# A change to a kernel

A Trainium2 kernel in Tile. Each change is traced through the code before it is run; then its result is given, and at the end why.

## The inputs

From the reference program:

~~~python
kernel_name = 'mk_macaron_d4_jaxref_r8_4f9ed2'
~~~

The reference program's inputs, by name, type and shape:

~~~text
L0_attn_x: float32 [4, 256, 256]
L0_attn_w_qkv: float32 [256, 768]
L0_attn_w_out: float32 [256, 256]
L0_attn_ln_scale: float32 [16]
L0_attn_ln_bias: float32 [16]
L0_ffn_lut: float32 [16]
L0_ffn_gate_idx: int32 [688, 256]
L0_ffn_up_idx: int32 [688, 256]
L0_ffn_down_idx: int32 [256, 688]
L1_attn_freqs: float32 [256, 32, 2]
L1_attn_wq_w: float32 [2048, 256]
L1_attn_wq_b: float32 [2048]
L1_attn_wkv_a_w: float32 [64, 256]
L1_attn_wkv_b_w: float32 [4096, 64]
L1_attn_norm_w: float32 [64]
L1_attn_out_w: float32 [256, 2048]
L1_attn_out_b: float32 [256]
L1_ffn_W_router: float32 [256, 8]
L1_ffn_We_gate: float32 [8, 256, 176]
L1_ffn_We_up: float32 [8, 256, 176]
L1_ffn_We_down: float32 [8, 176, 256]
L1_ffn_Ws_gate: float32 [256, 352]
L1_ffn_Ws_up: float32 [256, 352]
L1_ffn_Ws_down: float32 [352, 256]
L2_attn_Wq: float32 [256, 2048]
L2_attn_Wk: float32 [256, 2048]
L2_attn_Wv: float32 [256, 2048]
L2_attn_Wa: float32 [256, 16]
L2_attn_ba: float32 [16]
L2_attn_Wb: float32 [256, 16]
L2_attn_bb: float32 [16]
L2_attn_Wg: float32 [256, 2048]
L2_attn_Wo: float32 [2048, 256]
L2_attn_qcw: float32 [2048, 4]
L2_attn_qcb: float32 [2048]
L2_attn_kcw: float32 [2048, 4]
L2_attn_kcb: float32 [2048]
L2_attn_vcw: float32 [2048, 4]
L2_attn_vcb: float32 [2048]
L2_attn_ln_w: float32 [128]
L2_attn_ln_b: float32 [128]
L2_ffn_gate_w: float32 [64, 256]
L2_ffn_gate_up_proj: float32 [64, 256, 192]
L2_ffn_down_proj: float32 [64, 96, 256]
L2_ffn_shared_gate_w: float32 [192, 256]
L2_ffn_shared_up_w: float32 [192, 256]
L2_ffn_shared_down_w: float32 [256, 192]
L3_attn_wq: float32 [256, 256]
L3_attn_wk: float32 [256, 64]
L3_attn_wv: float32 [256, 64]
L3_attn_wo: float32 [256, 256]
L3_attn_wiq: float32 [256, 16]
L3_attn_wik: float32 [256, 16]
L3_attn_cwa: float32 [16]
L3_attn_cwb: float32 [16]
L3_ffn_w_up_q: int32 [1024, 256]
L3_ffn_w_up_scale: float32 [1024, 4]
L3_ffn_b_up: float32 [1024]
L3_ffn_w_up_lora_a: float32 [256, 16]
L3_ffn_w_up_lora_b: float32 [16, 1024]
L3_ffn_w_down_q: int32 [256, 1024]
L3_ffn_w_down_scale: float32 [256, 16]
L3_ffn_b_down: float32 [256]
L3_ffn_w_down_lora_a: float32 [1024, 16]
L3_ffn_w_down_lora_b: float32 [16, 256]
~~~

## The kernel

This version passes the check below. Parts that the changes do not touch are left out, as marked.

~~~python
from contextlib import ExitStack, contextmanager
from types import SimpleNamespace
import numpy as np
import concourse.bass as bass
import concourse.tile as tile
from concourse import mybir
F32 = mybir.dt.float32
I32 = mybir.dt.int32
U32 = mybir.dt.uint32
AF = mybir.ActivationFunctionType
ALU = mybir.AluOpType
AX = mybir.AxisListType
PSUM = bass.MemoryType.PSUM
DRAM = bass.MemoryType.DRAM
P = 128
B, S, D = 4, 256, 256
T = B * S
NT = T // P
KC = D // P
HALF = 512
SLOT = 4096
NEG = -1.0e30
def _constants():
    parts, at, n = [], {}, 0
    def put(name, a):
        nonlocal n
        a = np.ascontiguousarray(a, dtype=np.float32).reshape(P, -1)
        at[name] = (n, n + a.shape[1])
        parts.append(a)
        n += a.shape[1]
    p = np.arange(P)
    col = np.arange(P)
    put("ident", np.eye(P))
    put("before", (p[:, None] < col[None, :]))
    put("ones", np.ones((P, P)))
    put("iota", np.tile(np.arange(64.0), (P, 1)))
    put("trash", (64 * 64 + p)[:, None])
    tri = np.where(col[None, :] <= p[:, None], 0.0, NEG)
    put("causal", np.concatenate([tri, tri, np.zeros((P, P))], 1))
    pos = np.arange(S, dtype=np.float32).reshape(2, P).T
    inv = (1.0 / 10000.0 ** (np.arange(0, 16, 2, dtype=np.float32) / np.float32(16))).astype(np.float32)
    ang = (pos[:, :, None] * inv).astype(np.float32)
    c, s = np.cos(ang), np.sin(ang)
    put("cos_h", np.concatenate([c, c], 2))
    put("sin_h", np.concatenate([-s, s], 2))
    put("cos_p", np.stack([c, c], 3))
    put("sin_p", np.stack([-s, s], 3))
    blk = (np.arange(2)[None, :, None] * 8 + p[:, None, None] // 16) == np.arange(16)
# ... lines 49 to 61 stand in the diff
class Maker:
    def __init__(self, tc, io, ctx):
        self.tc, self.nc, self.io = tc, tc.nc, io
        nc = self.nc
        pool = lambda name, bufs, **kw: ctx.enter_context(tc.tile_pool(name=name, bufs=bufs, **kw))
        self.const = pool("const", 1)
        self.resid = pool("resid", 1)
        self.turn = 0
        self.ident = self.table(self.const, "ident")
        self.eps5 = self.const.tile([P, 1], F32, name="eps5")
# ... lines 72 to 77 left out
        self.xT = [self.resid.tile([P, KC, HALF], F32, name=f"xT{h}") for h in range(2)]
    def table(self, pool, name):
        a, b = CONST_AT[name]
        t = pool.tile([P, b - a], F32, name=f"t_{name}", bufs=1)
        self.nc.sync.dma_start(out=t, in_=self.io.consts[:, a:b])
        return t
    @contextmanager
    def banks(self, mm, tr, acc):
        assert mm + tr + acc <= 8
        with ExitStack() as ctx:
            pool = lambda name, bufs: ctx.enter_context(self.tc.tile_pool(name=name, bufs=bufs, space=PSUM))
            self.psum, self.pacc = pool("psum", mm), pool("pacc", acc)
            self.ptr = pool("ptr", tr) if tr else None
            yield
    def mm_bank(self):
        return self.psum.tile([P, 512], F32, name="mmb")
    def tr_bank(self):
        if self.ptr is None:
            return self.mm_bank()
        return self.ptr.tile([P, 512], F32, name="trb")
# ... lines 98 to 101 left out
        t = self.wts.tile([P, SLOT], F32, name="slot")
        return t[:, :n]
    def mm(self, out, pairs, **kw):
        last = len(pairs) - 1
        for i, (a, b) in enumerate(pairs):
            self.nc.tensor.matmul(out=out, lhsT=a, rhs=b, start=i == 0, stop=i == last, **kw)
    def tr(self, out, in_):
        n = in_.shape[0]
        self.nc.tensor.transpose(out, in_, self.ident[:n, :n])
    def copy(self, out, in_):
        self.turn ^= 1
        if self.turn:
            self.nc.vector.tensor_copy(out, in_)
        else:
            self.nc.scalar.copy(out, in_)
    def xk(self, k, t):
        return self.xT[t // 4][:, k, (t % 4) * P : (t % 4 + 1) * P]
    def row_bcast(self, pool, ap, n, name):
        t = pool.tile([P, n], F32, name=name)
        self.nc.sync.dma_start(out=t, in_=ap.partition_broadcast(P))
        return t
    def norm(self, keep=None):
        nc, tc = self.nc, self.tc
        with tc.tile_pool(name="norm", bufs=2) as wk:
            mv = wk.tile([P, NT, 2], F32, name="mv")
            for t in range(NT):
                st = wk.tile([P, 6], F32, name="st")
                nc.vector.bn_stats(st, self.x[t])
                nc.vector.bn_aggr(mv[:, t, :], st)
            sd = wk.tile([P, NT], F32, name="sd")
            nc.scalar.activation(sd, mv[:, :, 1], AF.Sqrt, bias=self.eps5)
            rs = wk.tile([P, NT], F32, name="rs")
            nc.vector.reciprocal(rs, sd)
            for t in range(NT):
                xn = keep[t] if keep is not None else wk.tile([P, D], F32, name="xn", bufs=3)
                nc.vector.tensor_scalar(xn, self.x[t], mv[:, t, 0:1], rs[:, t : t + 1], ALU.subtract, ALU.mult)
                tb = self.tr_bank()
                for k in range(KC):
                    self.tr(tb[:, k * P : (k + 1) * P], xn[:, k * P : (k + 1) * P])
                self.copy(
                    self.xT[t // 4][:, :, (t % 4) * P : (t % 4 + 1) * P],
                    tb[:, : KC * P].rearrange("p (k t) -> p k t", k=KC),
                )
    def gated(self, wk, half, wg, wu, sizes, name):
        nc = self.nc
        h = wk.tile([P, len(sizes), HALF], F32, name=name)
        for f, n in enumerate(sizes):
            g, u = self.mm_bank(), self.mm_bank()
            self.mm(g[:n], [(wg(k, f), self.xT[half][:, k, :]) for k in range(KC)])
            self.mm(u[:n], [(wu(k, f), self.xT[half][:, k, :]) for k in range(KC)])
            sg = wk.tile([P, HALF], F32, name="sg")
            nc.scalar.activation(sg[:n], g[:n], AF.Silu)
            nc.vector.tensor_tensor(h[:n, f, :], sg[:n], u[:n], ALU.mult)
# ... lines 155 to 174 stand in the diff
    s = m.slot(2 * 688 * 2)
    w.g = s[:, : 2 * 688].rearrange("p (k o) -> p k o", k=2)
    w.u = s[:, 2 * 688 :].rearrange("p (k o) -> p k o", k=2)
    s = m.slot(2 * 768 + 2 * 256 + 6 * 256)
    w.qkv = s[:, : 2 * 768].rearrange("p (k o) -> p k o", k=2)
    w.o = s[:, 2 * 768 : 2 * 1024].rearrange("p (k o) -> p k o", k=2)
    w.d = s[:, 2 * 1024 :].rearrange("p (f o) -> p f o", f=6)
    with m.tc.tile_pool(name="l0w", bufs=1) as wk:
        lut = m.row_bcast(wk, io.L0_ffn_lut, 16, "lut")
        idx = []
        for name in ("gate", "up"):
# ... lines 186 to 190 left out
            idx.append(t.rearrange("p c d -> p (c d)"))
        t = wk.tile([P, 2, 688], I32, name="idx_down")
        nc.sync.dma_start(out=t, in_=io.L0_ffn_down_idx.rearrange("(c p) d -> p c d", p=P))
        idx.append(t.rearrange("p c d -> p (c d)"))
        nc.sync.dma_start(out=w.qkv, in_=io.L0_attn_w_qkv.rearrange("(k p) o -> p k o", p=P))
        nc.sync.dma_start(out=w.o, in_=io.L0_attn_w_out.rearrange("(k p) o -> p k o", p=P))
        nat = []
        for n, t in enumerate(idx):
            width = t.shape[1]
            a = wk.tile([P, width], F32, name=f"nat{n}")
            for c in range(16):
# ... lines 202 to 204 left out
                e = wk.tile([P, 1536], F32, name="one", bufs=2)
                nc.vector.tensor_scalar(e[:, :width], t, float(c), lut[:, c : c + 1], ALU.is_equal, ALU.mult)
                nc.vector.tensor_tensor(a, a, e[:, :width], ALU.add)
            nat.append(a)
        for a, out in ((nat[0], w.g), (nat[1], w.u)):
            a = a.rearrange("p (c d) -> p c d", c=6)
            for k in range(KC):
                for c0, n in ((0, 4), (4, 2)):
                    tb = m.tr_bank()
                    for c in range(c0, c0 + n):
                        r = P if c < 5 else 48
                        m.tr(tb[:, (c - c0) * P : (c - c0) * P + r], a[:r, c, k * P : (k + 1) * P])
# ... lines 217 to 219 left out
        for f in range(6):
            r = P if f < 5 else 48
            tb = m.tr_bank()
            for c in range(2):
                m.tr(tb[:r, c * P : (c + 1) * P], a[:, c, f * P : f * P + r])
            m.copy(w.d[:r, f, :], tb[:r, :256])
    return w
def l0_ffn(m, w):
    m.norm()
    sizes = [P] * 5 + [48]
    with m.tc.tile_pool(name="l0f", bufs=2) as wk:
        for half in range(2):
# ... lines 232 to 242 left out
def l0_attn(m, w):
    nc, io = m.nc, m.io
    m.norm()
    with m.tc.tile_pool(name="l0a", bufs=2) as wk:
        sc = m.row_bcast(wk, io.L0_attn_ln_scale, 16, "sc")
        bi = m.row_bcast(wk, io.L0_attn_ln_bias, 16, "bi")
        cos, sin = (m.table(wk, n).rearrange("p (i d) -> p i d", i=2) for n in ("cos_h", "sin_h"))
        heads = lambda a: a.unsqueeze(1).to_broadcast([P, 32, 16])
        dims = lambda a: a.unsqueeze(2).to_broadcast([P, 32, 16])
        for b in range(B):
            qT = wk.tile([P, 4, S], F32, name="qT")
            kT = wk.tile([P, 4, S], F32, name="kT")
            v1 = [wk.tile([P, 16, 17], F32, name=f"v1_{i}") for i in range(2)]
            for i in range(2):
                t = 2 * b + i
                qk, v = m.mm_bank(), m.mm_bank()
                m.mm(qk, [(m.xk(k, t), w.qkv[:, k, :512]) for k in range(KC)])
                m.mm(v[:, :256], [(m.xk(k, t), w.qkv[:, k, 512:]) for k in range(KC)])
# ... lines 261 to 267 left out
                for a, z in ((0, 8), (8, 0)):
                    nc.vector.tensor_tensor(
                        sw[:, :, a : a + 8], raw[:, :, z : z + 8],
                        sin[:, i, a : a + 8].unsqueeze(1).to_broadcast([P, 32, 8]), ALU.mult,
                    )
                nc.vector.tensor_tensor(r, r, sw, ALU.add)
                mean = wk.tile([P, 32], F32, name="mean")
                nc.vector.tensor_reduce(mean, r, AX.X, ALU.add)
                nc.vector.tensor_scalar(mean, mean, 1.0 / 16, None, ALU.mult)
                nc.vector.tensor_tensor(r, r, dims(mean), ALU.subtract)
                sq = wk.tile([P, 32, 16], F32, name="sq")
                nc.scalar.activation(sq, r, AF.Square)
                var = wk.tile([P, 32], F32, name="var")
                nc.vector.tensor_reduce(var, sq, AX.X, ALU.add)
                sd = wk.tile([P, 32], F32, name="sd")
                nc.scalar.activation(sd, var, AF.Sqrt, bias=m.eps5, scale=1.0 / 16)
# ... lines 284 to 287 left out
                pad = wk.tile([P, 32, 32], F32, name="pad")
                nc.gpsimd.memset(pad[:, :, 16:], 0.0)
                nc.vector.tensor_tensor(pad[:, :, :16], r, heads(bi), ALU.add)
                pad = pad.rearrange("p h d -> p (h d)")
                for n, out in ((0, qT), (1, kT)):
                    tb = m.tr_bank()
                    for g in range(4):
                        m.tr(tb[:, g * P : (g + 1) * P], pad[:, (n * 4 + g) * P : (n * 4 + g + 1) * P])
                    m.copy(out[:, :, i * P : (i + 1) * P], tb.rearrange("p (g t) -> p g t", g=4))
            outs = [m.acc_bank() for _ in range(2)]
            for h in range(16):
                g, rows = h // 4, slice(32 * (h % 4), 32 * (h % 4) + 16)
                s = m.mm_bank()
                kh, qh = kT[rows, g, :], qT[rows, g, :]
# ... lines 302 to 331 left out
def router(m, wk, wr, experts, keep):
# ... lines 333 to 336 left out
    wide = lambda a: a.unsqueeze(2).to_broadcast([P, NT, experts])
# ... lines 338 to 351 left out
    at = wk.tile([P, NT, keep], F32, name="r_at")
# ... lines 353 to 355 left out
    nc, io = m.nc, m.io
# ... lines 357 to 373 left out
def l1_ffn(m, w):
    nc = m.nc
    m.norm()
    with m.tc.tile_pool(name="l1f", bufs=2) as wk:
        val, at = router(m, wk, w.r, 8, 2)
# ... lines 379 to 385 left out
        for half in range(2):
# ... lines 387 to 418 left out
def l1_attn_weights(m):
    nc, io = m.nc, m.io
# ... lines 421 to 430 left out
    with m.tc.tile_pool(name="l1w", bufs=2) as wk:
# ... lines 432 to 504 left out
def l1_attn(m, w):
    nc = m.nc
    m.norm()
    scale = float(np.float32(1.0) / np.sqrt(np.float32(128)))
    with m.tc.tile_pool(name="l1a", bufs=2) as wk:
# ... lines 510 to 513 left out
        for t in range(NT):
# ... lines 515 to 518 left out
            sq = wk.tile([P, 64], F32, name="sq")
# ... lines 520 to 522 left out
        nc.scalar.activation(sd, ss, AF.Sqrt, bias=m.eps6, scale=1.0 / 64)
# ... lines 524 to 530 left out
        for b in range(B):
            half, at = b // 2, (b % 2) * S
            v = [wk.tile([P, 2048], F32, name=f"v{i}") for i in range(2)]
            for i in range(2):
                t = 2 * b + i
                for c in range(4):
                    vp = m.mm_bank()
# ... lines 538 to 585 left out
def l2_ffn_weights(m):
    nc, io = m.nc, m.io
# ... lines 588 to 592 left out
    with m.tc.tile_pool(name="l2w", bufs=1) as wk:
# ... lines 594 to 615 left out
def l2_ffn(m, w):
    nc, io = m.nc, m.io
    E, K, CAP = 64, 6, 64
    with ExitStack() as ctx:
        pool = lambda name, bufs, **kw: ctx.enter_context(m.tc.tile_pool(name=name, bufs=bufs, **kw))
        one = pool("l2f1", 1)
# ... lines 622 to 626 left out
        m.norm(keep=xn)
        iota, trash = m.table(one, "iota"), m.table(one, "trash")
        place = one.tile([P, NT, E], F32, name="place")
        wt = one.tile([P, NT, K], F32, name="wt")
        rows = one.tile([P, NT * K], I32, name="rows")
        with m.tc.tile_pool(name="l2r", bufs=1) as wk:
            val, at = router(m, wk, w.r, E, K)
# ... lines 634 to 636 left out
            for k in range(K):
# ... lines 638 to 641 left out
                else:
                    nc.vector.tensor_tensor(sel, sel, eq, ALU.add)
                eqs.append(eq)
            before, ones = m.table(wk, "before"), m.table(wk, "ones")
# ... lines 646 to 648 left out
            for t in range(NT):
                m.mm(cnt[:, t * E : (t + 1) * E], [(before, sel[:, t, :]), (ones, run)])
                if t + 1 < NT:
                    nxt = wk.tile([P, E], F32, name="run", bufs=2)
                    nc.vector.tensor_tensor(nxt, run, sel[:, t, :], ALU.add)
                    run = nxt
            nc.vector.scalar_tensor_tensor(
                place, cnt.rearrange("p (t e) -> p t e", t=NT), 1.0, sel, ALU.add, ALU.mult
            )
            nc.vector.tensor_scalar(place, place, -1.0, None, ALU.add)
            pk = wk.tile([P, NT, K], F32, name="pk")
            for k in range(K):
                pr = wk.tile([P, NT, E], F32, name="pr", bufs=2)
                nc.vector.tensor_tensor(pr, eqs[k], place, ALU.mult)
                nc.vector.tensor_reduce(pk[:, :, k], pr, AX.X, ALU.add)
            kept = wk.tile([P, NT, K], F32, name="kept")
            nc.vector.tensor_scalar(kept, pk, float(CAP), None, ALU.is_lt)
            nc.vector.tensor_tensor(wt, val[:, :, :K], kept, ALU.mult)
            row = wk.tile([P, NT, K], F32, name="row")
            nc.vector.scalar_tensor_tensor(row, at, float(CAP), pk, ALU.mult, ALU.add)
            nc.vector.tensor_scalar(row, row, trash, None, ALU.subtract)
            nc.vector.tensor_tensor(row, row, kept, ALU.mult)
            nc.vector.tensor_scalar(row, row, trash, None, ALU.add)
            nc.vector.tensor_copy(rows, row.rearrange("p t k -> p (t k)"))
        wk = pool("l2f", 2)
        y = [one.tile([P, D], F32, name=f"y{t}") for t in range(NT)]
        for g in range(8):
# ... lines 676 to 685 left out
            acc = [m.acc_bank() for _ in range(KC)]
            for t in range(NT):
                hot = wk.tile([P, 8, CAP], F32, name="hot", bufs=3)
                nc.vector.tensor_tensor(
                    hot, place[:, t, 8 * g : 8 * g + 8].unsqueeze(2).to_broadcast([P, 8, CAP]),
                    iota.unsqueeze(1).to_broadcast([P, 8, CAP]), ALU.is_equal,
# ... lines 692 to 700 left out
            for q in range(2):
# ... lines 702 to 711 left out
                nc.scalar.activation(sg, hp[:, :, 0, :], AF.Silu)
# ... lines 713 to 724 left out
        for half in range(2):
            cols = lambda f: slice(f * 96, f * 96 + 96)
# ... lines 727 to 731 left out
        for t in range(NT):
            for k in range(K):
                got = wk.tile([P, D], F32, name="got", bufs=6)
                nc.gpsimd.indirect_dma_start(
                    out=got, out_offset=None, in_=eo,
                    in_offset=bass.IndirectOffsetOnAxis(ap=rows[:, t * K + k : t * K + k + 1], axis=0),
                )
                nc.vector.scalar_tensor_tensor(y[t], got, wt[:, t, k : k + 1], y[t], ALU.mult, ALU.add)
            m.add_to_x(t, y[t], 0.5)
def l2_attn_weights(m):
    nc, io = m.nc, m.io
    w = SimpleNamespace()
    w.ab = m.small.tile([P, KC, 32], F32, name="l2_ab")
    w.ba = m.small.tile([16, 1], F32, name="l2_ba")
# ... lines 746 to 749 left out
    nc.sync.dma_start(out=w.ba, in_=io.L2_attn_ba.unsqueeze(1))
    w.bb = m.row_bcast(m.small, io.L2_attn_bb, 16, "l2_bb")
    w.ln = m.small.tile([P, 2], F32, name="l2_ln")
    nc.sync.dma_start(out=w.ln[:, 0:1], in_=io.L2_attn_ln_w.unsqueeze(1))
    nc.sync.dma_start(out=w.ln[:, 1:2], in_=io.L2_attn_ln_b.unsqueeze(1))
    nc.vector.tensor_scalar(w.ln, w.ln, 0.5, None, ALU.mult)
    w.conv = m.small.tile([P, 3, 5, 16], F32, name="l2_conv")
    with m.tc.tile_pool(name="l2aw", bufs=1) as wk:
        tb = m.tr_bank()
        for i, n in enumerate("qkv"):
            taps = wk.tile([16, P, 4], F32, name=f"taps{i}")
            nc.sync.dma_start(out=taps, in_=getattr(io, f"L2_attn_{n}cw").rearrange("(h p) j -> h p j", h=16))
            bias = wk.tile([16, P], F32, name=f"bias{i}")
            nc.sync.dma_start(out=bias, in_=getattr(io, f"L2_attn_{n}cb").rearrange("(h p) -> h p", h=16))
            for j in range(5):
                at = (i * 5 + j) * 16
                m.tr(tb[:, at : at + 16], taps[:, :, j] if j < 4 else bias)
        m.copy(w.conv, tb[:, :240].rearrange("p (i j h) -> p i j h", i=3, j=5))
    return w
def l2_attn(m, w):
# ... lines 770 to 775 stand in the diff
        one = pool("l2a1", 1)
# ... lines 777 to 795 stand in the diff
                m.mm(ps[:16], [(w.ab[:, k, :16], m.xT[half][:, k, :]) for k in range(KC)])
                nc.scalar.activation(
                    aT[:, 2 * half : 2 * half + 2].rearrange("h b c t -> h (b c t)"), ps[:16], AF.Sigmoid, bias=w.ba
                )
            ps = m.mm_bank()
            for t in range(NT):
                m.mm(ps[:, t * 16 : t * 16 + 16], [(m.xk(k, t), w.ab[:, k, 16:]) for k in range(KC)])
            nc.vector.tensor_tensor(
                beta, ps[:, : NT * 16].rearrange("p (t h) -> p t h", t=NT),
                w.bb.unsqueeze(1).to_broadcast([P, NT, 16]), ALU.add,
# ... lines 806 to 808 left out
            rec = pre.tile([16, 2, 1024], F32, name="rec")
# ... lines 810 to 812 left out
            d0 = pre.tile([16, B, C], F32, name="d0")
            d1 = pre.tile([16, B, C], F32, name="d1")
            tot = pre.tile([16, B, C], F32, name="tot")
            nc.vector.tensor_copy(d0, aT[:, :, 1, :])
            nc.gpsimd.memset(d0[:, :, 0:1], 0.0)
            nc.gpsimd.memset(d1, 0.0)
            nc.vector.tensor_copy(d1[:, :, 0:1], aT[:, :, 1, 0:1])
            flat = lambda x: x.rearrange("h b t -> h (b t)")
            nc.vector.tensor_tensor_scan(flat(tot), flat(d0), flat(d1), 0.0, ALU.mult, ALU.add)
            second = lambda i: rec[:, :, 512 + 256 * i : 768 + 256 * i].rearrange("h x (b t) -> h x b t", b=2)
            by_half = tot.rearrange("h (x b) t -> h x b t", x=2)
            nc.gpsimd.memset(second(1)[:, :, :, 0:1], 1.0)
            for x in range(2):
                nc.vector.tensor_copy(second(0)[:, x], by_half[:, x])
# ... lines 827 to 922 stand in the diff
                    m.mm(xp[rows(q + 1), c, :], [(lt[rows(q), c, rows(q + 1)], inv[rows(q), 0, c, :])])
            x5 = wk.tile([P, G, 32], F32, name="x5")
            for q in (1, 3):
                nc.scalar.copy(x5[rows(q)], xp[rows(q)])
            for q in range(4):
# ... lines 928 to 933 stand in the diff
                m.mm(ip[rows(1), c, :], [(inv[rows(1), 1, c, :], x5[rows(1), c, :])])
                for q in (0, 2):
                    m.mm(ip[rows(q), c, :], [(x5[rows(q + 1), c, :], inv[rows(q + 1), 1, c, :])])
# ... lines 937 to 974 stand in the diff
                m.mm(ps[:, b], [(full[:, 2 * b, :], r0[:, b, :])])
            nc.scalar.copy(of_chunk(0), ps)
            yield
# ... lines 978 to 991 stand in the diff
                m.mm(ps[:, b], [(full[:, 2 * b + 1, :], r1[:, b, :])])
            nc.vector.tensor_copy(of_chunk(1), ps)
            yield
            op = m.acc_bank().rearrange("p (c d) -> p c d", c=G)
            for c in range(G):
                pairs = [(att[:, c, :], u[:, c, :])]
                if c % 2:
# ... lines 999 to 1008 stand in the diff
        def finish(half, g, wg, wo):
            while done.get((half, g), 0) < 4:
                yield
            o, sd = outs[half, g], sums[half, g]
            nc.scalar.activation(sd, sd, AF.Sqrt, bias=eps, scale=1.0 / P)
            nc.vector.reciprocal(sd, sd)
            for c in range(G):
                t = half * G + c
                z = wk.tile([P, 4, C], F32, name="z")
                nc.gpsimd.tensor_tensor(z, o[:, c], sd[:, c, :].unsqueeze(2).to_broadcast([P, 4, C]), ALU.mult)
                gp = m.mm_bank()
                for i in range(4):
                    m.mm(gp[:, i * C : (i + 1) * C], [(wg[:, k, i * C : (i + 1) * C], m.xk(k, t)) for k in range(KC)])
                th = wk.tile([P, 4 * C], F32, name="th")
                nc.scalar.activation(th, gp, AF.Tanh, scale=0.5)
                yield
                tb = m.tr_bank()
                for i in range(4):
                    m.tr(tb[:, i * C : (i + 1) * C], z[:, i, :])
                zT = wk.tile([P, 4 * C], F32, name="zT")
                nc.scalar.activation(zT, tb, AF.Identity, bias=w.ln[:, 1:2], scale=w.ln[:, 0:1])
                nc.vector.scalar_tensor_tensor(zT, th, 1.0, zT, ALU.add, ALU.mult)
                yield
                res = m.acc_bank()[:, :D]
# ... lines 1033 to 1055 stand in the diff
    s = m.slot(4096)
    w.up = s[:, :2048].rearrange("p (k f) -> p k f", k=KC)
    w.down = s[:, 2048:].rearrange("p (f d) -> p f d", f=8)
    w.ua = m.small.tile([P, KC, 16], F32, name="l3_ua")
    w.ub = m.small.tile([16, 1024], F32, name="l3_ub")
    w.da = m.small.tile([P, 8, 16], F32, name="l3_da")
    w.db = m.small.tile([17, D], F32, name="l3_db")
    w.bu = m.small.tile([P, 8], F32, name="l3_bu")
    nc.sync.dma_start(out=w.ua, in_=io.L3_ffn_w_up_lora_a.rearrange("(k p) r -> p k r", p=P))
    nc.sync.dma_start(out=w.ub, in_=io.L3_ffn_w_up_lora_b)
    nc.sync.dma_start(out=w.da, in_=io.L3_ffn_w_down_lora_a.rearrange("(f p) r -> p f r", p=P))
    nc.sync.dma_start(out=w.db[:16], in_=io.L3_ffn_w_down_lora_b)
    nc.sync.dma_start(out=w.db[16:17], in_=io.L3_ffn_b_down.unsqueeze(0))
    with m.tc.tile_pool(name="l3w", bufs=1) as wk:
        bu = wk.tile([8, P], F32, name="bu")
        nc.sync.dma_start(out=bu, in_=io.L3_ffn_b_up.rearrange("(f p) -> f p", p=P))
        tb = m.tr_bank()
        m.tr(tb[:, :8], bu)
        m.copy(w.bu, tb[:, :8])
        for name, rows, cols in (("up", 8, D), ("down", 2, 1024)):
            q = wk.tile([P, rows * cols // 64, 64], I32, name=f"q_{name}")
            sc = wk.tile([P, rows * cols // 64], F32, name=f"s_{name}")
            a = wk.tile([P, rows * cols // 64, 64], F32, name=f"w_{name}")
            nc.sync.dma_start(
                out=q.rearrange("p (c g) i -> p c (g i)", c=rows),
                in_=getattr(io, f"L3_ffn_w_{name}_q").rearrange("(c p) d -> p c d", p=P),
            )
            nc.sync.dma_start(
                out=sc.rearrange("p (c g) -> p c g", c=rows),
                in_=getattr(io, f"L3_ffn_w_{name}_scale").rearrange("(c p) g -> p c g", p=P),
            )
            nc.vector.scalar_tensor_tensor(
                a, q, -7.5, sc.unsqueeze(2).to_broadcast([P, rows * cols // 64, 64]), ALU.add, ALU.mult
            )
            a = a.rearrange("p (c g) i -> p c (g i)", c=rows)
            if name == "up":
                for k in range(KC):
                    for g in range(2):
                        tb = m.tr_bank()
                        for i in range(4):
                            m.tr(tb[:, i * P : (i + 1) * P], a[:, 4 * g + i, k * P : (k + 1) * P])
                        m.copy(w.up[:, k, g * 512 : (g + 1) * 512], tb)
            else:
                for g in range(4):
                    tb = m.tr_bank()
                    for i in range(4):
                        f, c = 2 * g + i // 2, i % 2
                        m.tr(tb[:, i * P : (i + 1) * P], a[:, c, f * P : (f + 1) * P])
                    m.copy(w.down[:, 2 * g : 2 * g + 2, :], tb.rearrange("p (f d) -> p f d", f=2))
    return w
def l3_ffn(m, w):
    nc = m.nc
    m.norm()
    with m.tc.tile_pool(name="l3f", bufs=2) as wk:
        for half in range(2):
            xh = m.xT[half]
            ps = m.mm_bank()
            m.mm(ps[:16], [(w.ua[:, k, :], xh[:, k, :]) for k in range(KC)])
            low = wk.tile([16, HALF], F32, name="low")
            m.copy(low, ps[:16])
            h = wk.tile([P, 8, HALF], F32, name="h")
            for f in range(8):
                fs = slice(f * P, (f + 1) * P)
                ps = m.mm_bank()
                m.mm(ps, [(w.up[:, k, fs], xh[:, k, :]) for k in range(KC)] + [(w.ub[:, fs], low)])
                nc.scalar.activation(h[:, f, :], ps, AF.Relu, bias=w.bu[:, f : f + 1])
# ... lines 1122 to 1126 left out
            for q in range(4):
                qs = slice(q * P, (q + 1) * P)
# ... lines 1129 to 1131 left out
def l3_attn_weights(m):
    nc, io = m.nc, m.io
    w = SimpleNamespace()
    s = m.slot(768 + 512)
    w.qkv = s[:, :768].rearrange("p (k f) -> p k f", k=KC)
    w.o = s[:, 768:].rearrange("p (k f) -> p k f", k=KC)
    for name, a, b in (("wq", 0, 256), ("wk", 256, 320), ("wv", 320, 384)):
        nc.sync.dma_start(out=w.qkv[:, :, a:b], in_=getattr(io, f"L3_attn_{name}").rearrange("(k p) f -> p k f", p=P))
    nc.sync.dma_start(out=w.o, in_=io.L3_attn_wo.rearrange("(k p) f -> p k f", p=P))
    w.c = m.small.tile([64, 2], F32, name="l3_c")
    for i, n in enumerate("ab"):
        for h in range(4):
            nc.sync.dma_start(out=w.c[16 * h : 16 * h + 16, i : i + 1], in_=getattr(io, f"L3_attn_cw{n}").unsqueeze(1))
    return w
def softmax(m, wk, e, src, scale, name):
    nc = m.nc
    p, g, n = src.shape
    wide = lambda a: a.unsqueeze(2).to_broadcast([p, g, n])
    st = wk.tile([p, g], F32, name=name + "_m")
    nc.vector.tensor_reduce(st, src, AX.X, ALU.max)
    nc.vector.tensor_tensor(e, src, wide(st), ALU.subtract)
    nc.scalar.activation(e, e, AF.Exp, scale=scale)
    sm = wk.tile([p, g], F32, name=name + "_s")
    nc.vector.tensor_reduce(sm, e, AX.X, ALU.add)
    nc.vector.reciprocal(sm, sm)
    nc.vector.tensor_tensor(e, e, wide(sm), ALU.mult)
def l3_attn(m, w):
    nc = m.nc
    m.norm()
    with m.tc.tile_pool(name="l3a1", bufs=1) as one, m.tc.tile_pool(name="l3a", bufs=2) as wk:
        cos, sin = (m.table(one, n).rearrange("p (i d r) -> p i d r", i=2, r=2) for n in ("cos_p", "sin_p"))
        block = m.table(one, "block").rearrange("p (i h s) -> p i h s", i=2, h=8)
        diag = m.table(one, "diag").rearrange("p (h s) -> p h s", h=8)
        cw = one.tile([64, 2, 4], F32, name="cw")
        for i in range(2):
            nc.vector.tensor_scalar(cw[:, i, :], diag[:64, :4, 0], w.c[:, i : i + 1], None, ALU.mult)
        both = one.tile([8, 4], F32, name="both")
        nc.vector.tensor_tensor(both, m.ident[:8, :4], m.ident[:8, 4:8], ALU.add)
        nc.vector.tensor_scalar(both, both, 0.5, None, ALU.mult)
        for b in range(B):
            qT = wk.tile([P, 2, S], F32, name="qT")
            kT = wk.tile([64, S], F32, name="kT")
            rot, raws = [], []
            for i in range(2):
                t = 2 * b + i
                ps = m.mm_bank()
                m.mm(ps[:, :384], [(m.xk(k, t), w.qkv[:, k, :]) for k in range(KC)])
# ... lines 1179 to 1182 left out
                for a in range(2):
                    wide = lambda x: x[:, i, :, a].unsqueeze(1).to_broadcast([P, 20, 8])
# ... lines 1185 to 1204 left out
            wt = wk.tile([P, 2, 4], F32, name="wt")
# ... lines 1206 to 1239 left out
            for i in range(2):
# ... lines 1241 to 1246 left out
                att = wk.tile([P, 16, 16], F32, name="att")
# ... lines 1248 to 1262 left out
def program(tc, io):
    with ExitStack() as ctx:
        m = Maker(tc, io, ctx)
        nc = m.nc
        slots = lambda: tc.tile_pool(name="wts", bufs=6)
        with tc.tile_pool(name="small2", bufs=1) as small2:
            with m.banks(4, 2, 2), slots() as m.wts:
# ... lines 1270 to 1273 left out
                with tc.tile_pool(name="small1", bufs=1) as m.small:
# ... lines 1275 to 1283 left out
            with m.banks(4, 2, 2), slots() as m.wts:
                l2_ffn(m, w)
                with tc.tile_pool(name="small3", bufs=1) as m.small:
# ... lines 1287 to 1296 left out
    io, arrays = SimpleNamespace(), {}
# ... lines 1298 to 1308 left out
    io.consts = give("consts", CONSTS)
    out = nc.dram_tensor("out_0_dram", (B, S, D), F32, kind="ExternalOutput").ap()
    io.out = out.rearrange("b s d -> (b s) d")
# ... lines 1312 to 1319 left out
~~~

## The check

Each version is built for the chip and then run in the instruction-level simulator with its race detector on. The run must end, and the outputs must be finite and agree with the reference within bounds. A version can fail by a data race, a semaphore race, a deadlock, NaN or inf, wrong values, a read of memory that it has not written, or a refusal by the build. The simulator fills memory that was never written with NaN and refuses most reads of bytes that still belong to an earlier tile. Tile gives a tile its slot at its first write; tiles of one tag take their slots in the order in which the code first writes them, while other ready work may be reordered; a deadlock over slots is found when the kernel is built.

## Change 1, to the kernel above

~~~diff
--- before.py
+++ after.py
@@ -49,13 +49,8 @@
     put("block", np.repeat(blk[:, :, None, :], 8, 2))
     put("diag", np.repeat(((p[:, None] // 16) == np.arange(8))[:, :, None], 16, 2))
     put("centre", np.eye(P) - 1.0 / P)
-    put("ident32", np.tile(np.eye(32), (4, 1)))
-    merge = np.zeros((P, 5, 2, 16))
-    for k in range(5):
-        w = 1 << k
-        mate = (p[:, None] % 32 // (2 * w)) == np.arange(16)[None, :] // w
-        odd = ((p // w) % 2 == 1)[:, None]
-        merge[:, k, 0], merge[:, k, 1] = mate & odd, mate & ~odd
+    odd = (p // 16 % 2 == 1)[:, None, None]
+    merge = np.broadcast_to(np.concatenate([odd, ~odd], 1), (P, 2, 16))
     put("merge", merge)
     return np.concatenate(parts, 1), at
 CONSTS, CONST_AT = _constants()
@@ -155,20 +150,23 @@
         return h
     def add_to_x(self, t, got, scale):
         self.nc.vector.scalar_tensor_tensor(self.x[t], got, scale, self.x[t], ALU.mult, ALU.add)
-def staggered(parts, width, apart):
-    parts, live, turn = iter(parts), [], apart
-    more = True
+def turns(parts, width, apart):
+    parts, live, turn, more = iter(parts), [], 0, True
     while more or live:
         if more and len(live) < width and (not live or turn >= apart):
-            part = next(parts, None)
-            more = part is not None
+            new = next(parts, None)
+            more = new is not None
             if more:
-                live.append(part)
+                live.append(new)
                 turn = 0
         turn += 1
         for g in list(live):
             if next(g, live) is live:
                 live.remove(g)
+        yield
+def staggered(parts, width, apart):
+    for _ in turns(parts, width, apart):
+        pass
 def l0_weights(m):
     nc, io = m.nc, m.io
     w = SimpleNamespace()
@@ -770,6 +768,7 @@
     nc, io = m.nc, m.io
     m.norm()
     C, G = P, 4
+    AHEAD = 10
     ident = m.ident
     with ExitStack() as ctx:
         pool = lambda name, bufs, **kw: ctx.enter_context(m.tc.tile_pool(name=name, bufs=bufs, **kw))
@@ -777,19 +776,18 @@
         centre = m.table(one, "centre")
         eps = one.tile([P, 1], F32, name="eps")
         nc.gpsimd.memset(eps, 1e-5 / P)
-        small = m.table(one, "ident32")
-        keep = one.tile([P, 5, 2, G, 16], mybir.dt.uint8, name="keep")
-        spare = [one.tile([P, G, 32], F32, name=f"spare{i}") for i in range(4)]
-        whole = [one.tile([P, G, C], F32, name=f"whole{i}") for i in range(4)]
+        keep = one.tile([P, 2, 32, 16], mybir.dt.uint8, name="keep")
+        tri = [one.tile([P, 1056], F32, name=f"tri{i}") for i in range(2)]
+        whole = [one.tile([P, G, C], F32, name=f"whole{i}") for i in range(3)]
         upper = [one.tile([64, G, 64], F32, name=f"upper{i}") for i in range(2)]
-        for t in spare + whole + upper:
+        for t in tri + whole + upper:
             nc.gpsimd.memset(t, 0.0)
         scr = pool("l2ad", 1, space=DRAM).tile([16, 2, 1024], F32, name="scr")
         beta = one.tile([P, NT, 16], F32, name="beta")
         with m.tc.tile_pool(name="l2a0", bufs=1) as pre:
-            merge = m.table(pre, "merge").rearrange("p (n i j) -> p n i j", n=5, i=2)
-            for c in range(G):
-                nc.gpsimd.tensor_copy(keep[:, :, :, c, :], merge)
+            merge = m.table(pre, "merge").rearrange("p (o j) -> p o j", o=2)
+            nc.gpsimd.tensor_copy(keep, merge.unsqueeze(2).to_broadcast([P, 2, 32, 16]))
+            nc.gpsimd.memset(tri[1].rearrange("p (a b) -> p a b", b=33)[:, :, 0:1], 1.0)
             aT = pre.tile([16, B, 2, C], F32, name="aT")
             for half in range(2):
                 ps = m.mm_bank()
@@ -827,96 +825,109 @@
                 nc.vector.tensor_copy(second(1)[:, x, :, 1:], by_half[:, x, :, : C - 1])
             nc.sync.dma_start(out=scr, in_=rec)
         wk = pool("l2a", 2)
-        def weights(h):
+        rows = lambda q, n=32: slice(q * n, q * n + n)
+        def block(a, n, odd):
+            return a.rearrange("p c (j z i) -> p (c j) z i", z=2, i=n)[:, :, odd, :]
+        def weights(h, which):
             ws = []
-            for n in "qkv":
+            for n in which:
                 t = wk.tile([P, KC, C], F32, name=f"w{n}")
                 nc.sync.dma_start(
                     out=t, in_=getattr(io, f"L2_attn_W{n}")[:, h * C : (h + 1) * C].rearrange("(k p) f -> p k f", p=P)
                 )
                 ws.append(t)
             return ws
-        done = {}
-        outs, sums, turn = {}, {}, [0]
-        def head(h, half, ws):
-            g, unit = h // 4, 2 * h + half
-            xh = m.xT[half]
-            bc = wk.tile([P, 1024], F32, name="bc", bufs=3)
-            nc.sync.dma_start(out=bc, in_=scr[h, half, :].partition_broadcast(P))
-            dg = wk.tile([P, G, C], F32, name="dg")
+        def project(y, i, h, half, wt):
+            ps = m.mm_bank()
+            m.mm(ps, [(wt[:, k, :], m.xT[half][:, k, :]) for k in range(KC)])
+            tap = lambda j: w.conv[:, i, j, h : h + 1]
+            nc.scalar.activation(y, ps, AF.Identity, bias=tap(4), scale=tap(3))
+            ps, yi = (a.rearrange("p (b t) -> p b t", b=2) for a in (ps, y))
+            for j in (2, 1, 0):
+                d = 3 - j
+                nc.vector.scalar_tensor_tensor(
+                    yi[:, :, d:], ps[:, :, : S - d], tap(j), yi[:, :, d:], ALU.mult, ALU.add
+                )
+            nc.scalar.activation(y, y, AF.Silu)
+        done, outs, sums, keys, groups = {}, {}, {}, {}, {}
+        def key(h, half, wt):
+            g, at = h // 4, (half * 4 + h % 4) * G
+            bc = wk.tile([P, 512], F32, name="bca")
+            nc.sync.dma_start(out=bc, in_=scr[h, half, :512].partition_broadcast(P))
+            dg = wk.tile([P, G, C], F32, name="dg", bufs=1)
             nc.gpsimd.tensor_tensor(
                 dg, ident.unsqueeze(1).to_broadcast([P, G, C]),
                 beta[:, half * G : half * G + G, h].unsqueeze(2).to_broadcast([P, G, C]), ALU.mult,
             )
-            inv = wk.tile([P, 2, G, 32], F32, name="inv", bufs=4)
-            nc.gpsimd.tensor_copy(inv.rearrange("p o c t -> p (o c) t"), small.unsqueeze(1).to_broadcast([P, 2 * G, 32]))
-            dec = wk.tile([P, 1 + G * C], F32, name="dec", bufs=3)
+            dec = wk.tile([P, 1 + G * C], F32, name="dec", bufs=AHEAD)
             nc.gpsimd.memset(dec[:, 0:1], 0.0)
-            nc.vector.tensor_tensor_scan(
-                dec[:, 1:], bc[:, :512], dg.rearrange("p c t -> p (c t)"), 0.0, ALU.mult, ALU.add
-            )
-            y = wk.tile([P, 3, 2 * S], F32, name="y", bufs=4)
-            for i in (1, 0, 2):
-                ps = m.mm_bank()
-                m.mm(ps, [(ws[i][:, k, :], xh[:, k, :]) for k in range(KC)])
-                ps = ps.rearrange("p (b t) -> p b t", b=2)
-                pad = wk.tile([P, 2, S + 3], F32, name="pad", bufs=3)
-                nc.gpsimd.memset(pad[:, :, :3], 0.0)
-                tap = lambda j: w.conv[:, i, j, h : h + 1]
-                yi = y[:, i, :].rearrange("p (b t) -> p b t", b=2)
-                nc.scalar.copy(pad[:, :, 3:], ps)
-                nc.scalar.activation(yi, ps, AF.Identity, bias=tap(4), scale=tap(3))
-                for j in range(3):
-                    nc.vector.scalar_tensor_tensor(yi, pad[:, :, j : j + S], tap(j), yi, ALU.mult, ALU.add)
-                nc.scalar.activation(y[:, i, :], y[:, i, :], AF.Silu)
-                yield
-            col = lambda i, c: y[:, i, c * C : (c + 1) * C]
-            kk, kq = (m.mm_bank().rearrange("p (c t) -> p c t", c=G) for _ in range(2))
-            for i, ps in ((1, kk), (0, kq)):
-                for c in range(G):
-                    m.mm(ps[:, c], [(col(1, c), col(i, c))])
-            lt = wk.tile([P, G, C], F32, name="lt", bufs=3)
+            nc.vector.tensor_tensor_scan(dec[:, 1:], bc, dg.rearrange("p c t -> p (c t)"), 0.0, ALU.mult, ALU.add)
+            kT = wk.tile([P, G * C], F32, name="kT", bufs=AHEAD)
+            project(kT, 1, h, half, wt)
+            yield
+            kk = m.mm_bank().rearrange("p (c t) -> p c t", c=G)
+            for c in range(G):
+                m.mm(kk[:, c], [(kT[:, c * C : (c + 1) * C], kT[:, c * C : (c + 1) * C])])
+            lt = wk.tile([P, G, C], F32, name="lt", bufs=AHEAD)
             nc.vector.scalar_tensor_tensor(
                 lt, kk, -1.0, dec[:, : G * C].rearrange("p (c t) -> p c t", c=G), ALU.mult, ALU.mult
             )
-            att = wk.tile([P, G, C], F32, name="att", bufs=4)
-            nc.vector.tensor_tensor(att, kq, dec[:, 1:].rearrange("p (c t) -> p c t", c=G), ALU.mult)
-            yield
-            rows = lambda q, n=32: slice(q * n, q * n + n)
-            lc = wk.tile([P, 2, G, 32], F32, name="lc", bufs=3)
+            keys[h, half] = dec, kT, lt
+            if g not in groups:
+                groups[g] = SimpleNamespace(n=0, lc=wk.tile([P, 32, 32], F32, name="lc"))
             for q in range(4):
-                nc.gpsimd.tensor_copy(lc[rows(q), 1], lt[rows(q), :, rows(q)])
-            nc.vector.transpose(*(lc[:, o].rearrange("p c i -> p (c i)") for o in range(2)))
-            def block(a, n, odd):
-                return a.rearrange("p c (j z i) -> p (c j) z i", z=2, i=n)[:, :, odd, :]
-            def merge(o, n, level, data):
-                nc.vector.copy_predicated(
-                    block(inv[:, o], n, o), keep[:, level, o].rearrange("p c (j i) -> p (c j) i", i=n), data
-                )
-            merge(1, 1, 0, block(lc[:, 1], 1, 1))
-            merge(0, 1, 0, block(lc[:, 0], 1, 0))
-            every = [(c, rows(q)) for c in range(G) for q in range(4)]
-            for level in range(1, 5):
+                nc.gpsimd.tensor_copy(groups[g].lc[rows(q), at : at + G, :], lt[rows(q), :, rows(q)])
+            groups[g].n += 1
+            yield
+        def solve(g):
+            while g not in groups or groups[g].n < 8:
                 yield
-                n = 1 << level
-                part = lambda a, c, r, odd: block(a[r, c : c + 1], n, odd)
-                wide = lambda a: a.rearrange("p c (j i) -> p c j i", i=n)
-                xp = m.mm_bank()[:, :64].rearrange("p (c z) -> p c z", c=G)
-                for c, r in every:
-                    m.mm(wide(xp[r, c : c + 1])[:, 0], [(lc[r, 1, c, :], part(inv[:, 0], c, r, 0))])
-                turn[0] += 1
-                xs = spare[turn[0] % 4]
-                nc.scalar.copy(block(xs, n, 0), xp.rearrange("p c (j i) -> p (c j) i", i=n))
-                yield
-                ip = m.mm_bank()[:, :128].rearrange("p (o c z) -> p o c z", o=2, c=G)
-                for c, r in every:
-                    m.mm(wide(ip[r, 1, c : c + 1])[:, 0], [(xs[r, c, :], part(inv[:, 1], c, r, 1))])
-                for c, r in every:
-                    m.mm(wide(ip[r, 0, c : c + 1])[:, 0], [(inv[r, 1, c, :], part(xs, c, r, 0))])
-                for o in (1, 0):
-                    merge(o, n, level, ip[:, o].rearrange("p c (j i) -> p (c j) i", i=n))
-            yield
-            full, low = whole[unit % 4], upper[unit % 2]
+            r = groups[g]
+            low, out = tri
+            nc.vector.transpose(low[:, :1024], r.lc.rearrange("p n t -> p t n"))
+            pairs = lambda a: a.rearrange("p (z r) -> p z r", z=2)[:, :, :512].rearrange("p z (t s) -> p z t s", s=32)
+            l_, o_ = pairs(low), pairs(out)
+            yield
+            for t in range(1, 16):
+                pr = wk.tile([P, 2, t, t], F32, name="pr", bufs=1)
+                nc.vector.tensor_tensor(
+                    pr, l_[:, :, t, :t].unsqueeze(2).to_broadcast([P, 2, t, t]),
+                    o_[:, :, :t, :t].rearrange("p z k s -> p z s k"), ALU.mult,
+                )
+                nc.vector.tensor_reduce(o_[:, :, t, :t], pr, AX.X, ALU.add)
+                if t % 3 == 0:
+                    yield
+            r.inv = inv = wk.tile([P, 2, 32, 32], F32, name="inv")
+            sq = out[:, :1024].rearrange("p (t s) -> p t s", s=32)
+            nc.vector.transpose(inv[:, 1].rearrange("p n t -> p t n"), sq)
+            nc.vector.transpose(inv[:, 0].rearrange("p n s -> p s n"), sq.rearrange("p t s -> p s t"))
+            yield
+            n = 16
+            every = [(c, rows(q)) for c in range(32) for q in range(4)]
+            xp = m.mm_bank().rearrange("p (c z) -> p c z", z=n)
+            for c, q in every:
+                m.mm(xp[q, c], [(r.lc[q, c, :], inv[q, 0, c, :n])])
+            xs = low[:, :1024].rearrange("p (c z) -> p c z", z=32)
+            nc.scalar.copy(xs[:, :, :n], xp)
+            yield
+            ip = [m.mm_bank().rearrange("p (c z) -> p c z", z=n) for o in range(2)]
+            for c, q in every:
+                m.mm(ip[1][q, c], [(xs[q, c, :], inv[q, 1, c, n:])])
+            for c, q in every:
+                m.mm(ip[0][q, c], [(inv[q, 1, c, :], xs[q, c, :n])])
+            for o in range(2):
+                at = slice(o * n, o * n + n)
+                nc.vector.copy_predicated(inv[:, o, :, at], keep[:, o], ip[o])
+            yield
+            r.ready = True
+        def head(h, half, wq, wv):
+            g, unit = h // 4, 4 * half + h % 4
+            dec, kT, lt = keys.pop((h, half))
+            inv = groups[g].inv[:, :, unit * G : unit * G + G, :]
+            bc = wk.tile([P, 512], F32, name="bcb")
+            nc.sync.dma_start(out=bc, in_=scr[h, half, 512:].partition_broadcast(P))
+            turn = (2 * h + half)
+            full, low = whole[turn % 3], upper[turn % 2]
             xp = m.mm_bank()[:, :128].rearrange("p (c i) -> p c i", c=G)
             for c in range(G):
                 for q in (0, 2):
@@ -928,6 +939,8 @@
                 nc.gpsimd.tensor_copy(full[rows(q), :, rows(q)], inv[rows(q), 1])
             for q in range(2):
                 nc.gpsimd.tensor_copy(low[rows(q), :, rows(q)], inv[rows(q), 0])
+            qT = wk.tile([P, G * C], F32, name="qT")
+            project(qT, 0, h, half, wq)
             yield
             ip = m.mm_bank()[:, :128].rearrange("p (c i) -> p c i", c=G)
             for c in range(G):
@@ -937,38 +950,45 @@
             nc.scalar.copy(low[rows(1), :, rows(0)], ip[rows(1)])
             for q in (0, 2):
                 nc.vector.tensor_copy(full[rows(q), :, rows(q + 1)], ip[rows(q)])
+            vT = wk.tile([P, G * C], F32, name="vT")
+            project(vT, 2, h, half, wv)
             yield
             top, bottom = rows(0, 64), rows(1, 64)
             xp = m.mm_bank()[:, :256].rearrange("p (c i) -> p c i", c=G)
             for c in range(G):
                 m.mm(xp[bottom, c, :], [(lt[top, c, bottom], low[:, c, :])])
-            x6 = wk.tile([P, G, 64], F32, name="x6")
+            x6 = wk.tile([P, G, 64], F32, name="x6", bufs=1)
             nc.scalar.copy(x6[bottom], xp[bottom])
+            kq = m.mm_bank().rearrange("p (c t) -> p c t", c=G)
+            for c in range(G):
+                m.mm(kq[:, c], [(kT[:, c * C : (c + 1) * C], qT[:, c * C : (c + 1) * C])])
+            att = wk.tile([P, G, C], F32, name="att")
+            nc.vector.tensor_tensor(att, kq, dec[:, 1:].rearrange("p (c t) -> p c t", c=G), ALU.mult)
             yield
             ip = m.mm_bank()[:, :256].rearrange("p (c i) -> p c i", c=G)
             for c in range(G):
                 m.mm(ip[top, c, :], [(x6[bottom, c, :], full[bottom, c, bottom])])
             nc.vector.tensor_copy(full[top, :, bottom], ip[top])
-            yield
             two = lambda a: a[:, :256].rearrange("p (b t) -> p b t", b=2)
-            vp, kp = two(m.mm_bank()), two(m.tr_bank())
+            vp, kp = two(m.mm_bank()), two(m.mm_bank())
             for b in range(2):
-                m.mm(vp[:, b], [(col(2, 2 * b), centre)])
-                m.tr(kp[:, b], col(1, 2 * b))
-            r0 = wk.tile([P, 2, C], F32, name="r0")
+                at = slice(2 * b * C, 2 * b * C + C)
+                m.mm(vp[:, b], [(vT[:, at], centre)])
+                m.tr(kp[:, b], kT[:, at])
+            r0 = wk.tile([P, 2, C], F32, name="r0", bufs=1)
             nc.scalar.copy(r0, vp)
-            kd = wk.tile([P, 2, C], F32, name="kd")
+            kd = wk.tile([P, 2, C], F32, name="kd", bufs=1)
             last = dec[:, 1:].rearrange("p (b z) -> p b z", b=2)[:, :, C - 1 : C]
             nc.vector.tensor_tensor(kd, kp, last.to_broadcast([P, 2, C]), ALU.mult)
-            ka = wk.tile([P, 2, C], F32, name="ka")
-            of = lambda i: y[:, i, :].rearrange("p (b z t) -> p b z t", b=2, z=2)[:, :, 1, :]
+            ka = wk.tile([P, 2, C], F32, name="ka", bufs=1)
+            of = lambda a: a.rearrange("p (b z t) -> p b z t", b=2, z=2)[:, :, 1, :]
             nc.vector.scalar_tensor_tensor(
-                ka, of(1), -1.0, bc[:, 768:].rearrange("p (b t) -> p b t", b=2), ALU.mult, ALU.mult
+                ka, of(kT), -1.0, bc[:, 256:].rearrange("p (b t) -> p b t", b=2), ALU.mult, ALU.mult
             )
-            qa = wk.tile([P, 2, C], F32, name="qa")
-            nc.gpsimd.tensor_tensor(qa, of(0), bc[:, 512:768].rearrange("p (b t) -> p b t", b=2), ALU.mult)
-            yield
-            u = wk.tile([P, G, C], F32, name="u", bufs=3)
+            qa = wk.tile([P, 2, C], F32, name="qa", bufs=1)
+            nc.gpsimd.tensor_tensor(qa, of(qT), bc[:, :256].rearrange("p (b t) -> p b t", b=2), ALU.mult)
+            yield
+            u = wk.tile([P, G, C], F32, name="u")
             of_chunk = lambda z: u.rearrange("p (b z) t -> p b z t", b=2)[:, :, z, :]
             ps = two(m.mm_bank())
             for b in range(2):
@@ -978,14 +998,15 @@
             ps = two(m.mm_bank())
             for b in range(2):
                 m.mm(ps[:, b], [(kd[:, b, :], u[:, 2 * b, :])])
-            st = wk.tile([P, 2, C], F32, name="st")
+            st = wk.tile([P, 2, C], F32, name="st", bufs=1)
             nc.scalar.copy(st, ps)
             yield
             ps = two(m.mm_bank())
             for b in range(2):
-                m.mm(ps[:, b], [(col(2, 2 * b + 1), centre), (ka[:, b, :], st[:, b, :])])
-            r1 = wk.tile([P, 2, C], F32, name="r1")
-            nc.vector.tensor_copy(r1, ps)
+                at = slice((2 * b + 1) * C, (2 * b + 2) * C)
+                m.mm(ps[:, b], [(vT[:, at], centre), (ka[:, b, :], st[:, b, :])])
+            r1 = wk.tile([P, 2, C], F32, name="r1", bufs=1)
+            nc.scalar.copy(r1, ps)
             yield
             ps = two(m.mm_bank())
             for b in range(2):
@@ -999,10 +1020,10 @@
                     pairs.append((qa[:, c // 2, :], st[:, c // 2, :]))
                 m.mm(op[:, c], pairs)
             if (half, g) not in outs:
-                outs[half, g] = wk.tile([P, G, 4, C], F32, name="o", bufs=4)
+                outs[half, g] = wk.tile([P, G, 4, C], F32, name="o")
                 sums[half, g] = wk.tile([P, G, 4], F32, name="ss", bufs=4)
             nc.scalar.copy(outs[half, g][:, :, h % 4, :], op)
-            sq = wk.tile([P, G, C], F32, name="sq")
+            sq = wk.tile([P, G, C], F32, name="sq", bufs=1)
             nc.scalar.activation(sq, op, AF.Square)
             nc.vector.tensor_reduce(sums[half, g][:, :, h % 4], sq, AX.X, ALU.add)
             done[half, g] = done.get((half, g), 0) + 1
@@ -1033,23 +1054,43 @@
                 m.mm(res, [(zT[:, i * C : (i + 1) * C], wo[:, i, :]) for i in range(4)])
                 m.add_to_x(t, res, 1.0)
                 yield
-        def parts():
-            for g in range(4):
+        def ends(g):
+            wg = wk.tile([P, KC, 512], F32, name="wg", bufs=1)
+            nc.sync.dma_start(
+                out=wg, in_=io.L2_attn_Wg[:, g * 512 : (g + 1) * 512].rearrange("(k p) f -> p k f", p=P)
+            )
+            wo = wk.tile([P, 4, D], F32, name="wo", bufs=1)
+            nc.sync.dma_start(
+                out=wo, in_=io.L2_attn_Wo[g * 512 : (g + 1) * 512, :].rearrange("(h p) d -> p h d", p=P)
+            )
+            return wg, wo
+        def all_keys(g):
+            for half in range(2):
                 for h in range(4 * g, 4 * g + 4):
-                    ws = weights(h)
-                    for half in range(2):
-                        yield head(h, half, ws)
-                wg = wk.tile([P, KC, 512], F32, name="wg")
-                nc.sync.dma_start(
-                    out=wg, in_=io.L2_attn_Wg[:, g * 512 : (g + 1) * 512].rearrange("(k p) f -> p k f", p=P)
-                )
-                wo = wk.tile([P, 4, D], F32, name="wo")
-                nc.sync.dma_start(
-                    out=wo, in_=io.L2_attn_Wo[g * 512 : (g + 1) * 512, :].rearrange("(h p) d -> p h d", p=P)
-                )
+                    while 8 * g + 4 * half + h % 4 + 1 - sum(done.values()) > AHEAD:
+                        yield
+                    yield from key(h, half, *weights(h, "k"))
+        def all_heads(g):
+            while not hasattr(groups.get(g), "ready"):
+                yield
+            ws = ends(g)
+            def parts():
                 for half in range(2):
-                    yield finish(half, g, wg, wo)
-        staggered(parts(), 4, 6)
+                    for h in range(4 * g, 4 * g + 4):
+                        yield head(h, half, *weights(h, "qv"))
+                    yield finish(half, g, *ws)
+            yield from turns(parts(), 3, 4)
+        def ahead(g):
+            yield from all_keys(g)
+            yield from solve(g)
+        for _ in ahead(0):
+            pass
+        for g in range(4):
+            live = [all_heads(g)] + ([ahead(g + 1)] if g < 3 else [])
+            while live:
+                for a in list(live):
+                    if next(a, live) is live:
+                        live.remove(a)
 def l3_ffn_weights(m):
     nc, io = m.nc, m.io
     w = SimpleNamespace()
~~~

### Trace

1. Hunks in order.
 - `_constants`: `ident32` dropped; `merge` is now [P,2,16].
 - `turns` becomes a generator; `staggered` drains it.
 - Set-up: `AHEAD = 10`; `keep` [P,2,32,16] uint8; `tri` (2 x [P,1056]) replaces `spare`; `whole` goes from 4 to 3.
 - Body: `head` is split into `key`, `solve`, `head`. Tags `dec`, `kT`, `lt` get 10 slots; `lc`, `inv` cover eight units; `pr` is new; `project` drops `pad`.
 - Chunk part: `kp` moves to an mm bank; `x6`, `r0`, `kd`, `ka`, `qa`, `st`, `r1`, `sq` get one slot; `o` drops to 2.
 - Driver: `ends`, `all_keys`, `all_heads`, `ahead`.

2. Masks. `odd` has shape (P,1,1); the concatenation gives (P,2,1), broadcast to (P,2,16), hence 32 columns. `rearrange("p (o j) -> p o j", o=2)` fits, and the broadcast copy fills all of `keep`. `keep[:,0]` selects rows 16..31 of each 32-row block and `keep[:,1]` rows 0..15. No printed line still asks for `ident32`.

3. `tri`. Both tiles are zeroed, then `tri[1].rearrange("p (a b) -> p a b", b=33)[:, :, 0:1]` gets 1.0. Element 33a equals 32a+a, so these are the diagonal entries of a 32x32 matrix, a = 0..31. `pairs` splits 1056 into 2 x 528; 528 = 16*32+16, so z=1 begins at entry (16,16). The view ends at 528+512 = 1040, inside the tile.

4. What does the first transpose deliver? `lt[s,t]` is minus kk times the shifted decay, nonzero for t > s, so it holds N transposed. The input view is `lc` as (t, n). The engine transposes 32x32 blocks, so for fixed t the value at partition s, column n goes to partition n, column s. Thus `low[32q+n, 32t+s] = N_n[t,s]`: one block per partition, 32 x 4 = 128 blocks. The output is written as `low[:, :1024]` and the input has three dims; the element counts are both 1024. Whether the builder insists on equal ranks is not shown, and the Trainium skill does not say; this remains a small risk.

5. Substitution loop. t=1: `pr` is [P,2,1,1], l[1,0]*o[0,0], reduced into o[1,0]. t=7: `pr[z,s,k] = l[7,k]*o[k,s]`, 7x7, summed over k. t=15: 15x15, 1800 bytes. Entries k < s are zero and the diagonal is one, so row t is the sum of N[t,k]X[k,:]. This matches the unit triangular inverse. The upper entries and the lower-left 16x16 of `tri[1]` are never written after zeroing, so a later group starts clean: rows it reads are rewritten earlier in the same loop.

6. Return transposes. For `inv[:,1]`: partition n, (t,s) goes to partition s, giving `inv[s,1,n,t] = X[t,s]`. For `inv[:,0]`: `inv[t,0,n,s] = X[t,s]`. These are the orientations `full` and `low` consume, and together they write all 32x32 entries of both halves.

7. The 16-level merge. `xp` = N X[:, :16]; rows 16..31 are N21 X11. `ip[0]` = X times that, so rows 16..31 give X22 N21 X11, chosen by `keep[:,0]` into columns 0..15. `ip[1]` uses `xs[q, c, :]`, 32 columns, of which only 16 were copied. Are columns 16..31 unwritten? They hold old `low` entries: finite, same tile. They only reach output rows 16..31, which `keep[:,1]` rejects. Partitions of `ip` are fully written by the four quadrant matmuls per c. Each is a single start matmul, and row tile q writes quadrant q, so different row tiles do not share a bank and quadrant.

8. `project`. The old code read `pad` at t+j, which is `ps` at t+j-3; the new one adds `ps[:, :, : S - d]` to `yi[:, :, d:]` with d = 3-j. The same sum, and the first d columns keep only the bias and later taps, which equals padding with zeros. `scalar_tensor_tensor` has one PSUM tensor, which the Trainium skill's PSUM page allows.

9. Ten-slot tags. Key number n = 8g+4half+h%4 is traced when n+1-done <= 10, so done >= n-9. Heads finish in the same order, so units 0..n-10 are traced to the end, and slot n mod 10 has had its last reader. For n=8, 9 no wait; n=10 needs one head; n=15 needs six; n=31 needs 22. In phase g done grows from 8g to 8g+8, and the largest need there is 8(g+1)+7-9 = 8g+6. No endless loop in Python. `keys.pop` finds its entry, since `ahead(g)` ends before phase g.

10. One-slot tags. `turns(parts(), 3, 4)` starts heads at rounds 1, 5, 9. A head has nine stages: inverse and q; v; x6 and att; r0/kd/ka/qa; u0; st; r1; u1; op.
 - `r0`: written round 4, read 5; next write 8.
 - `kd`: read 6; next write 8.
 - `ka`: read 7; next write 8.
 - `st`: written 6, read to 9; next write 10.
 - `qa`: written 4, read by op in round 9; the next head writes it in round 8. This one overlaps.

11. Does the `qa` overlap lock? The second head's `qa` must wait for the first head's op. That op needs its own `att`, `u`, `st`, `qa` and an acc bank, all from earlier code; none depends on the second `qa`. The second `qa` is read only by its own op. Between them the key work can use other tags, and ready work may move past a write that lacks a slot. No cycle forms: only a short stall.

12. Two-slot tags. `att`: rounds 3 to 9, next 7, third 11. `u`: 5 to 9, next 9, third 13. `bcb`, `qT`, `vT`: readers end by stage 7 at latest (`vT`), third write eight rounds on. `o` is one per half; the next group's first write follows both `finish` parts, as `while live` drains them. `inv` and `lc` alternate between groups g and g+1; `inv` of g+2 comes in phase g+1, after group g's heads.

13. `whole[turn % 3]` with turn = 2h+half. For group 0 the order is 0,2,1,0 then 1,0,2,1; next group 2,1,0,2. No neighbours are equal. Equal at distance two (1,0,1,0): the old head's last read of `full` is stage 8, the newcomer's first write is round 9. `upper[turn % 2]` is the same tile for all four heads of a half, but its last use is stage 3 and the next head begins four rounds later. The zero regions are never overwritten.

14. Head slices. `key` writes `lc` at (half*4+h%4)*G; `head` cuts `inv` at unit*G with unit = 4*half+h%4. They agree. `bc[:, 256:]` of the second half is old 768.., and `bc[:, :256]` is old 512..768.

15. Space. The three ten-slot tags take about 61.5 KB, `inv` 16 KB, `lc` 8 KB, `o` 16 KB; saved are `y` 24 KB, 16 KB of `o`, about 6 KB of `pad`, 8 KB of `wg`/`wo` and the halved scratch. Net growth is around 4 KB. The surrounding pools stand in left-out lines, so no total can be formed.

16. Forecast. No fault found. The riskiest access is the one-slot `qa`, closed by the op in stage 9 depending only on earlier tiles; next are the strided block transposes, whose indices check out, with operand ranks and total space unseen. A pass is expected.

Verdict before the run: it passes the check (chance of passing: 77 in 100).

### Result

The version passed the check. It also gave the right result on a Trainium2 chip.

## Why change 1 passed

A near version deadlocked:

~~~text
DeadlockException: Deadlock detected!
Tile wg_11064 (needed by I-11065, InstDMACopy from kernel.py::1059) is waiting for a slot of tag 'wg' (without tag= or offset=, a tile's tag is its name) of pool 'l2a' (bufs=1); all of that tag's slots are held by wg_9172.
Tile wo_11066 (needed by I-11067, InstDMACopy from kernel.py::1063) is waiting for a slot of tag 'wo' (without tag= or offset=, a tile's tag is its name) of pool 'l2a' (bufs=1); all of that tag's slots are held by wo_9174.
[cut]
~~~

From that version to this one:

~~~diff
--- before.py
+++ after.py
@@ -1068,4 +1068,6 @@
             for half in range(2):
                 for h in range(4 * g, 4 * g + 4):
+                    while 8 * g + 4 * half + h % 4 + 1 - sum(done.values()) > AHEAD:
+                        yield
                     yield from key(h, half, *weights(h, "k"))
         def all_heads(g):
~~~

The place most easily broken is the ten-slot key buffers. Phase g traces the keys of group g+1 beside the heads of group g, and `dec`, `kT` and `lt` have `bufs=AHEAD`, which is 10. Key n reuses the slot of key n-10, which is free only after head n-10 has read it.

The line that keeps this right is `while 8 * g + 4 * half + h % 4 + 1 - sum(done.values()) > AHEAD:`. Key 15 waits for `done` = 6, key 31 for 22. So the readers of the old tile stand in the code ahead of the write that reuses its slot.

The near version lacks only that loop and its `yield`. There, key 15 can be traced before head 5 has read its tiles. The new `kT` write then waits, and `project` already holds an mm bank for it. Later heads take banks of the same tag in code order, so the readers likely wait behind the key.

The message prints only `wg` and `wo` waiting on `wg_9172` and `wo_9174`; the rest is cut. Those one-slot tags stand unchanged in the passing version, so they are likely the end of the chain: the earlier group's `finish` cannot run and free them. The rule of first writes in code order comes from the stated check.

The trace in hindsight. Step 9 decided it: the gate demands `done` of at least n-9, so units 0 to n-10 are traced before key n, with at most 8g+6 needed in phase g. The near run shows that removing this gate deadlocks.



Step 16 still ranked the one-slot `qa` riskiest, where the gate of step 9 was. Step 10 passed over `wg` and `wo`, also one-slot and named by the message; `while live` drains both `finish` parts before `ends` runs for the next group.

The pass settles step 4's doubt over operand ranks and step 15's over space, which rested on left-out pools. The chip result was reported separately.

To carry over. When a change lets a producer run ahead of its consumers through a tag of N slots, check that the code holds back the trace of item n until the readers of item n-N have been traced, or that those readers do not depend on the waiting write or on work behind it.
